# A change to a kernel

A Trainium2 kernel in Tile. Each change is traced through the code before it is run; then its result is given, and at the end why.

## The inputs

From the reference program:

~~~python
kernel_name = 'mk_gnn_preln_d1_gnn_r8_719f78'
~~~

The reference program's inputs, by name, type and shape:

~~~text
x: float32 [12500, 128]
src: int32 [212500]
dst: int32 [212500]
edge_attr_128: float32 [212500, 128]
edge_weight1: float32 [212500, 1]
L0_gnn_Wq: float32 [128, 128]
L0_gnn_bq: float32 [128]
L0_gnn_Wk: float32 [128, 128]
L0_gnn_bk: float32 [128]
L0_gnn_Wv: float32 [128, 128]
L0_gnn_bv: float32 [128]
L0_gnn_Wo: float32 [128, 128]
L0_gnn_bo: float32 [128]
L0_gnn_lam: float32 []
~~~

## The kernel

This version passes the check below. Parts that the changes do not touch are left out, as marked.

~~~python
from contextlib import ExitStack
import concourse.bass as bass
import concourse.tile as tile
from concourse import mybir
from concourse._compat import with_exitstack
F32 = mybir.dt.float32
BF = mybir.dt.bfloat16
I32 = mybir.dt.int32
AF = mybir.ActivationFunctionType
ALU = mybir.AluOpType
AX = mybir.AxisListType
PSUM = bass.MemoryType.PSUM
DRAM = bass.MemoryType.DRAM
HEADS = 8
# ... lines 15 to 20 left out
def general_path(ctx: ExitStack, tc: tile.TileContext, x, src, dst, edge_attr,
                              edge_weight, Wq, bq, Wk, bk, Wv, bv, Wo, bo, lam, out):
    nc = tc.nc
    N, F = x.shape
    E = src.shape[0]
    P = 128
    NH = -(-N // P)
    NREST = N - (NH - 1) * P
    NPART, NFIN = 14, 7
# ... lines 30 to 32 left out
    B = 4
# ... lines 34 to 52 left out
    nc.vector.tensor_scalar(ident_hi, ident, float(P), None, op0=ALU.mult)
# ... lines 54 to 57 left out
    slots = consts.tile([P, P], BF, name="slots")
    nc.gpsimd.iota(slots, pattern=[[1, P]], base=0, channel_multiplier=0,
                   allow_small_or_imprecise_dtypes=True)
# ... lines 61 to 69 left out
    def node_rows(t, lo, hi):
        return t[lo * P:hi * P, :].rearrange("(h p) f -> p h f", p=P)
    nc.vector.memset(x_sb[:, NH - 1, :], 0.0)
    for lo in range(0, NH, NPART):
        hi = min(lo + NPART, NH - 1)
        nc.sync.dma_start(x_sb[:, lo:hi, :], node_rows(x, lo, hi))
# ... lines 76 to 87 left out
    with tc.tile_pool(name="wload", bufs=2) as wload, \
            tc.tile_pool(name="wps", bufs=2, space=PSUM) as wps:
        for w, to in ((Wq, wqv[:, 0, :]), (Wv, wqv[:, 1, :]), (Wk, wk), (Wo, wo)):
            w_in = wload.tile([P, F], F32, name="w_in")
            nc.sync.dma_start(w_in, w)
            w_ps = wps.tile([P, F], F32, name="w_ps")
            nc.tensor.transpose(w_ps, w_in, ident)
            nc.scalar.copy(to, w_ps)
# ... lines 96 to 105 left out
    with tc.tile_pool(name="prep", bufs=1) as prep:
# ... lines 107 to 135 left out
    with tc.tile_pool(name="node", bufs=2) as node, \
            tc.tile_pool(name="node_ps", bufs=2, space=PSUM) as node_ps, \
            tc.tile_pool(name="hist", bufs=4) as hist, \
            tc.tile_pool(name="hist_ps", bufs=1, space=PSUM) as hist_ps:
        for lo in range(0, NH, NPART):
# ... lines 141 to 149 left out
            for i in range(NPART):
# ... lines 151 to 153 left out
                h_ps = node_ps.tile([P, P], F32, name="h_ps")
                nc.tensor.transpose(h_ps, h, ident)
                hT = node.tile([P, P], F32, name="hT", bufs=3)
                nc.scalar.activation(hT, h_ps, AF.Relu)
                qv_ps = node_ps.tile([P, 2, F], F32, name="qv_ps")
                nc.tensor.matmul(qv_ps, ones, bqv, start=True, stop=False)
                nc.tensor.matmul(qv_ps, hT, wqv, start=False, stop=True)
                nc.scalar.copy(q_sb[:, i, :], qv_ps[:, 0, :])
                nc.scalar.copy(v_sb[:, lo + i, :], qv_ps[:, 1, :])
# ... lines 163 to 176 left out
        before = hist.tile([P, 1], F32, name="before", bufs=1)
        nc.vector.tensor_copy(before, before_ps)
        nc.vector.tensor_scalar(end, upto, before, None, op0=ALU.add)
        nc.vector.tensor_sub(start, end, degree)
    def to_rows(pool, at, shape, name):
        p = shape[0]
        a = pool.tile([P] + shape[1:], I32, name=name + "_a")
        b = pool.tile([P] + shape[1:], I32, name=name + "_b")
        c = pool.tile([P] + shape[1:], I32, name=name + "_c")
        nc.vector.tensor_scalar(a[:p], at, P - 1, 4, op0=ALU.bitwise_and, op1=ALU.logical_shift_left)
        nc.vector.tensor_scalar(b[:p], at, 7, C - 1, op0=ALU.logical_shift_right, op1=ALU.bitwise_and)
        nc.vector.tensor_scalar(c[:p], at, 11, 11, op0=ALU.logical_shift_right,
                                op1=ALU.logical_shift_left)
        nc.vector.tensor_tensor(a[:p], a[:p], b[:p], op=ALU.bitwise_or)
        nc.vector.tensor_tensor(a[:p], a[:p], c[:p], op=ALU.bitwise_or)
        return a
    with tc.tile_pool(name="work", bufs=3) as work, \
            tc.tile_pool(name="tables", bufs=3) as tables, \
            tc.tile_pool(name="edge_ps", bufs=1, space=PSUM) as edge_ps:
        whole = edge_attr[:J * P, :].rearrange("(p j) f -> p j f", p=P)
        table = start
        for j, nb, p in groups:
            ea = work.tile([P, B, F], F32, name="ea", bufs=4)
# ... lines 200 to 203 left out
            qq = work.tile([P, B, 2, F], F32, name="qq", bufs=4)
# ... lines 205 to 209 left out
            oh_lo, oh_hi = one_hots(work, j, nb, p)
# ... lines 211 to 221 left out
            loT = work.tile([P, B, P], F32, name="loT", bufs=2)
            nc.scalar.copy(loT[:, :nb, :p], loT_ps[:, :nb, :p])
            first_ps = edge_ps.tile([P, B, NH], F32, name="first_ps")
            nexts = tables.tile([P, B, NH], F32, name="nexts")
            at = work.tile([P, 2, B], F32, name="at")
            for b in range(nb):
# ... lines 228 to 230 left out
                same = work.tile([P, P], F32, name="same", bufs=2)
# ... lines 232 to 235 left out
            for b in range(nb):
                own = work.tile([P, NH], F32, name="own", bufs=2)
# ... lines 238 to 240 left out
            place = work.tile([P, B], I32, name="place")
            nc.vector.tensor_add(place[:p, :nb], at[:p, 0, :nb], at[:p, 1, :nb])
            row = to_rows(work, place[:p, :nb], [p, nb], "row")
# ... lines 244 to 246 left out
            eT = work.tile([P, B, P], F32, name="eT", bufs=2)
            nc.scalar.copy(eT[:, :nb, :p], eT_ps[:, :nb, :p])
            k_ps = edge_ps.tile([P, B, F], F32, name="k_ps", bufs=2)
            nc.tensor.matmul(k_ps[:p, :nb, :], ones[:, :p], bk_row[:, :nb, :], start=True, stop=False)
            for b in range(nb):
                nc.tensor.matmul(k_ps[:p, b, :], eT[:, b, :p], wk, start=False, stop=(b == nb - 1))
            prod = work.tile([P, B, 3, F], F32, name="prod", bufs=2)
            nc.vector.tensor_mul(prod[:p, :nb, 0:2, :], qq[:p, :nb, :, :],
                                 k_ps[:p, :nb, None, :].to_broadcast([p, nb, 2, F]))
            nc.vector.tensor_mul(prod[:p, :nb, 2, :], qq[:p, :nb, 0, :], qq[:p, :nb, 1, :])
            line = work.tile([P, B, R], F32, name="line")
# ... lines 258 to 260 left out
            nc.scalar.copy(line[:p, :nb, ATT], att[:p, j:j + nb])
            nc.scalar.copy(line[:p, :nb, DST:],
# ... lines 263 to 270 left out
    W = 512
    NB = W // P
    lists = ordered.rearrange("(g s e c) r -> s e g (c r)", g=4, s=NS, e=P)
    kept = states.rearrange("(g s e c) r -> s e g c r", g=4, s=NS, e=P)
    with tc.tile_pool(name="scan", bufs=2) as scan, \
            tc.tile_pool(name="scan_ps", bufs=2, space=PSUM) as scan_ps, \
            tc.tile_pool(name="back_ps", bufs=2, space=PSUM) as back_ps:
        last_d, last_m, last_den, last_num = None, None, None, None
        for s in range(NS):
            ls = scan.tile([P, 4, C, R], F32, name="ls", bufs=3)
            nc.sync.dma_start(ls.rearrange("p g c r -> p g (c r)"), lists[s])
            for c0 in range(0, C, NB):
# ... lines 283 to 302 left out
                else:
                    nc.scalar.copy(d[:, 0:1], last_d)
                    nc.scalar.copy(m[:, 0:1], last_m)
                nc.scalar.copy(d[:, 1:], d_ps)
# ... lines 307 to 330 left out
                for i, t in enumerate((m[:, 1:], den, num)):
# ... lines 332 to 335 left out
                    nc.scalar.copy(ts[:, :, :, i, :].rearrange("p g b r -> p b g r"), t_ps)
                nc.sync.dma_start(kept[s, :, :, c0:c0 + NB, :].rearrange("e g c r -> e g (c r)"),
                                  ts.rearrange("p g b i r -> p g (b i r)"))
    with tc.tile_pool(name="ends", bufs=1) as ends, \
            tc.tile_pool(name="fin", bufs=2) as fin, \
            tc.tile_pool(name="fin_ps", bufs=2, space=PSUM) as fin_ps:
# ... lines 342 to 344 left out
        some = ends.tile([P, NH], F32, name="some")
        nc.vector.tensor_scalar(some, degree, 0.0, None, op0=ALU.is_gt)
# ... lines 347 to 355 left out
        rows = to_rows(ends, spot, [P, 4, NH], "rows")
        for lo in range(0, NH, NFIN):
            st = fin.tile([P, NFIN, 4, 3 * R], F32, name="st", bufs=3)
            for i in range(NFIN):
                for g in range(4):
                    nc.gpsimd.indirect_dma_start(
                        out=st[:, i, g, :], out_offset=None, in_=states,
                        in_offset=bass.IndirectOffsetOnAxis(ap=rows[:, g, lo + i:lo + i + 1], axis=0))
# ... lines 364 to 399 left out
            for i in range(0, NFIN, B):
# ... lines 401 to 404 left out
                hT = fin.tile([P, B, P], F32, name="hT")
                nc.scalar.copy(hT[:, :nb], h_ps[:, :nb])
                o_ps = fin_ps.tile([P, B, F], F32, name="o_ps")
                nc.tensor.matmul(o_ps[:, :nb, :], ones, bo_row[:, :nb, :], start=True, stop=False)
                for b in range(nb):
                    nc.tensor.matmul(o_ps[:, b, :], hT[:, b, :], wo, start=False, stop=(b == nb - 1))
                o = fin.tile([P, B, F], F32, name="o")
                nc.scalar.copy(o[:, :nb], o_ps[:, :nb])
# ... lines 413 to 415 left out
            hi = min(lo + NFIN, NH - 1)
            nc.sync.dma_start(node_rows(out, lo, hi), y[:, :hi - lo, :])
# ... lines 418 to 420 left out
def ordered_path(ctx: ExitStack, tc: tile.TileContext, flag, x, src, dst, edge_attr, edge_weight,
                 Wq, bq, Wk, bk, Wv, bv, Wo, bo, lam, out):
    nc = tc.nc
    N, F = x.shape
    E = src.shape[0]
    P = 128
    NI = -(-N // P)
    NP = P * NI
    BE, JN = 512, 4
    NB = -(-E // BE)
    S = 5
    T = (NB + S - 1) // S
    G = T - 1
    RB = 4
    RW = NB // RB
    RC = RB * BE
    EL = E - (NB - 1) * BE
    assert S * G + 1 == NB and NB % RB == 0 and EL % JN == 0
    W = 42
    K3 = 3 * W
    H3 = 3 * HEADS
    R = S * H3
    HEAD = 64
    NU, CU = NI // 2, 7
# ... lines 445 to 454 left out
        of = parts_of(u)
        t = -(-(UN * (u + 1) + NEAR - START * of[0]) // RATE)
        return t + 2 if len(of) == 1 and t < T else None
    def first_use(g):
        lo, hi = g * JN * P, (g + 1) * JN * P
        return min((t for t in range(G) for s in range(S)
                    if START * s + RATE * t - NEAR < hi and START * s + RATE * t + NEAR + W > lo),
# ... lines 462 to 475 left out
    FB = HEAD + BE
    far_d = dram.tile([(NB + 1) * FB], BF, name="far_d")
    sums = [dram.tile([NP, 2, 2 * H3], F32, name=f"sums{i}") for i in range(S)]
    pinned = {}
    def pin(inst):
        engine = str(inst.ins.engine)
        if engine in pinned:
            tc.add_manual_dep(inst.ins, pinned[engine], mybir.DependencyInfo(
                mybir.DependencyClass.NoSync, mybir.DependencyReason.DATA), reason="in order")
        pinned[engine] = inst.ins.name
        return inst
    consts = ctx.enter_context(tc.tile_pool(name="consts", bufs=1))
    jp = consts.tile([P, P], I32, name="jp")
    pin(nc.gpsimd.iota(jp, pattern=[[1, P]], base=0, channel_multiplier=-1))
    ident = consts.tile([P, P], F32, name="ident")
    pin(nc.vector.tensor_scalar(ident, jp, 0.0, None, op0=ALU.is_equal))
# ... lines 492 to 500 left out
    pin(nc.gpsimd.iota(threes, pattern=[[3, W]], base=0, channel_multiplier=-1,
                   allow_small_or_imprecise_dtypes=True))
    nc.vector.tensor_scalar(threes, threes, 0.0, None, op0=ALU.is_le)
    nc.vector.tensor_reduce(third, threes, AX.X, ALU.add)
    before = consts.tile([P, 1], F32, name="before")
# ... lines 506 to 519 left out
    blank = jp.bitcast(F32)[:, :2 * 2 * H3]
# ... lines 521 to 528 left out
    for to in ends_t:
# ... lines 530 to 536 left out
    ends_ab = consts.tile([P, REST * JN, 2, 2 * H3], F32, name="ends_ab")
# ... lines 538 to 543 left out
    gath = edges.enter_context(tc.tile_pool(name="gath", bufs=QQ))
    load = edges.enter_context(tc.tile_pool(name="load", bufs=2))
    sources = {}
    def load_sources(t, of=slice(0, S)):
# ... lines 548 to 559 left out
        lo = t if t < G else t - 1
        return lo, slice(0, S * G) if t < G else slice(1, S * G + 1)
    def fetch(t):
        if t >= T:
            return
        at, part = block_rows(t)
# ... lines 566 to 570 left out
        if t % 2 == 0:
# ... lines 572 to 574 left out
            of = bass.AP(far_d.tensor, far_d.offset + lo, [[G * FB, S], [0, H3], [1, n * FB]])
            pin(nc.sync.dma_start(fars[t // 2][:, :n].rearrange("r b f -> r (b f)"), of))
        far = fars[t // 2][:, t % 2]
        to = [mybir.EngineType.SP] if t < G - 1 else [mybir.EngineType.SP, mybir.EngineType.Activation]
# ... lines 579 to 585 left out
    def fetch_rows(t, of=range(S)):
# ... lines 587 to 610 left out
    def gather(g, held=None):
        if g < end:
            qq = qqs[g] = firsts[g] if g < FIRST else gath.tile([P, JN, F], F32, name="qq")
            for j in range(JN):
                rows = pin(nc.gpsimd.indirect_dma_start(
# ... lines 616 to 619 left out
                if held is not None:
                    tc.add_manual_dep(rows.ins, held, mybir.DependencyInfo(
# ... lines 622 to 633 left out
        at = s * G * BE
# ... lines 635 to 645 left out
    def gather_few():
        rows = gath.tile([P, JN, F], F32, name="qq")[:2 * EL]
        few["q"], few["ea"] = rows[:EL, 0:2, :], rows[:EL, 2, :]
        pin(nc.sync.dma_start(few["ea"], edge_attr[end * BE:, :]))
        pin(nc.gpsimd.indirect_dma_start(
            out=rows[:, 0, :], out_offset=None, in_=q_table,
            in_offset=bass.IndirectOffsetOnAxis(ap=few["i"], axis=0)))
        return rows
    def part_few(rows):
        pin(nc.sync.dma_start(rows[:EL, 1, :], rows[EL:, 0, :]))
# ... lines 656 to 658 left out
        to = to.rearrange("p (u k) f -> p u (k f)", k=2)
# ... lines 660 to 677 left out
        pin(nc.scalar.activation(of, sq, AF.Sqrt, bias=eps, scale=1.0 / F))
# ... lines 679 to 682 left out
    with tc.tile_pool(name="prep", bufs=1) as prep, \
            tc.tile_pool(name="node", bufs=2) as node, \
            tc.tile_pool(name="prep_ps", bufs=2, space=PSUM) as prep_ps, \
            tc.tile_pool(name="node_ps", bufs=3, space=PSUM) as node_ps:
# ... lines 687 to 702 left out
        def load_x(of):
            for g, n in of:
                n = len(range(g * JN, min(NI, (g + n) * JN)))
                nodes_in(xq[:, g * JN:g * JN + n, :], g * 2, n // 2, nc.sync)
        load_x(runs[:1])
        load_sources(0, slice(1, S))
        pin(nc.sync.dma_start(w_in[:, 0, :], Wq))
        load_x(runs[1:2])
        load_x(runs[2:8])
        load_sources(1)
        load_x(runs[8:])
# ... lines 714 to 736 left out
        def turn_edges(of, to, which=range(RB)):
# ... lines 738 to 747 left out
            return prep.tile([P, RC], BF, name="of", tag="of")[:RW]
        due = places.bitcast(F32)
        pin(nc.gpsimd.iota(due, pattern=[[RATE, T], [START, S]], base=0, channel_multiplier=0,
                           allow_small_or_imprecise_dtypes=True))
        def near_due():
            offset = prep.tile([1, T, S], F32, name="offset", tag="terms")
# ... lines 754 to 759 left out
        def cast_dst():
            pin(nc.scalar.copy(dst_f, dst_r))
# ... lines 762 to 782 left out
        def store_far():
            rows = far_d[:NB * FB].rearrange("(r a e) -> r a e", a=RB, e=FB)
            pin(nc.sync.dma_start(rows[:, :, HEAD:], got["cuts"].rearrange("r (a e) -> r a e", a=RB)))
            pin(nc.sync.dma_start(rows[:, :, :HEAD], got["heads"]))
# ... lines 787 to 789 left out
        def turn_w(i, to):
            w_ps = prep_ps.tile([P, F], F32, name="t_ps")
            pin(nc.tensor.transpose(w_ps, w_in[:, i, :], ident))
            pin(nc.scalar.copy(to, w_ps))
# ... lines 794 to 812 left out
        def turn_h(p):
            n = len(tiles_of(p))
            h_ps = node_ps.tile([P, JN, P], F32, name="h_ps")
            for b, i in enumerate(tiles_of(p)):
                pin(nc.tensor.transpose(h_ps[:, b, :], xq[:, i, :], ident))
            hT = hTs[p] = node.tile([P, JN, P], F32, name="hT", bufs=2)
            pin(nc.scalar.copy(hT[:, :n], h_ps[:, :n]))
        def nodes_q(p):
            n, g = len(tiles_of(p)), order[p]
            q_ps = node_ps.tile([P, JN, F], F32, name="q_ps")
# ... lines 823 to 833 left out
        def term_1(i):
            q3s[i] = node.tile([P, JN, 3, F], BF, name="q3", bufs=2)
            pin(nc.scalar.copy(q3s[i][:, :, 0, :], q_of(i)))
        def term_2(i):
            rest = rests[i] = prep_ps.tile([P, JN, F], F32, name="t_ps")
            pin(nc.tensor.matmul(rest, ident, q_of(i), start=True, stop=False))
            pin(nc.tensor.matmul(rest, minus_b, q3s[i][:, :, 0, :], start=False, stop=True))
            pin(nc.scalar.copy(q3s[i][:, :, 1, :], rest))
# ... lines 842 to 848 left out
        raw["hT"], raw["q"] = {}, {}
        def raw_measure(lo, hi, g):
# ... lines 851 to 854 left out
            if g == hi - 1:
                n = (hi - lo) * JN
                of, by = [raw[k][:, lo:hi, :].rearrange("p g j -> p (g j)") for k in ("inv", "shift")]
# ... lines 858 to 862 left out
        def raw_turn(g):
            h_ps = node_ps.tile([P, JN, P], F32, name="h_ps")
            for j in range(JN):
                pin(nc.tensor.transpose(h_ps[:, j, :], qqs[g][:, j, :], ident))
            hT = raw["hT"][g] = node.tile([P, JN, P], F32, name="hT", bufs=2)
            pin(nc.scalar.copy(hT, h_ps))
        def raw_product(g):
            q_ps = raw["q"][g] = node_ps.tile([P, JN, F], F32, name="q_ps")
            for j in range(JN):
                pin(nc.tensor.matmul(q_ps[:, j, :], raw["hT"][g][:, j, :], wq, start=(j == 0),
# ... lines 873 to 881 left out
        def beside(turn, *of):
            side.setdefault(turn, []).append(of)
# ... lines 884 to 892 left out
        for lo, turn in ((0, 7), (4, 11), (8, 15), (12, 20)):
            for g in range(lo, lo + 4):
                beside(turn + g - lo, raw_measure, lo, lo + 4, g)
            beside(turn + 4, raw_root)
            beside(turn + 5, raw_invert)
# ... lines 898 to 902 left out
        def aside(turn):
            for of in side.pop(turn, []):
# ... lines 905 to 910 left out
        def measure(n):
            for at in range(done[0], min(done[0] + n, NI)):
                lo, hi = parts[0]
                if at == lo:
                    now["tiles"] = node.tile([P, 20, 6], F32, name="stats", bufs=1)
                pin(nc.vector.bn_stats(now["tiles"][:, at - lo, :], row_of(at)))
                if at == hi - 1:
                    measured.append(sum_up(node, now["tiles"][:, :hi - lo], hi - lo, inv[:, lo:hi], shift[:, lo:hi]))
# ... lines 919 to 928 left out
        for g in range(-2, GN):
# ... lines 930 to 940 left out
            for of in range(RAW):
                turn = (5 * of - 30) // 4
                if max(turn, -2) == g:
# ... lines 944 to 950 left out
        for turn in range(GN, GN + 2):
            aside(turn)
        assert not side
    fin = ctx.enter_context(tc.tile_pool(name="fin", bufs=2))
    def unit_in(to, u):
        to = to.rearrange("p k f -> p (k f)")
# ... lines 957 to 964 left out
    def scores_of(ab, score):
        den, num = ab[:, :, 0, 0:H3], ab[:, :, 0, H3:]
        pin(nc.vector.tensor_scalar(den, den, 1e-30, None, op0=ALU.max))
        pin(nc.vector.reciprocal(den, den))
        pin(nc.vector.tensor_mul(num, num, den))
        pin(nc.vector.tensor_reduce(score, num.rearrange("p n (i h) -> p n h i", i=3), AX.X, ALU.add))
    class Nodes:
        def __init__(self, of):
            self.of = of
            self.n = 2 * len(of)
            self.h = self.hT = None
        def load_x(self, to=None):
            self.x = fin.tile([P, JN, F], F32, name="x_in", bufs=5) if to is None else to
            for i, u in enumerate(self.of):
                unit_in(self.x[:, 2 * i:2 * i + 2, :], u)
        def load_sums(self, to=None, more=None):
            self.ab = fin.tile([P, JN, 2, 2 * H3], F32, name="ab", bufs=3) if to is None else to
            for i, u in enumerate(self.of):
                both = slice(2 * i, 2 * i + 2)
                pin(nc.sync.dma_start(self.ab[:, both].rearrange("p k i c -> p k (i c)"),
                                      sums[parts_of(u)[0]][u * UN:(u + 1) * UN].rearrange(
                                          "(p k) i c -> p k (i c)", p=P)))
        def load_last(self, to, q, which):
            of = [u for u in self.of if len(parts_of(u)) > which]
            if of:
                s, i = parts_of(of[0])[which], self.of.index(of[0])
                assert all(parts_of(u)[which] == s for u in of) and of == self.of[i:i + len(of)]
                pin(q.dma_start(
                    to[:, 2 * i:2 * (i + len(of))].rearrange("p (u k) i c -> p u (k i c)", k=2),
                    sums[s][of[0] * UN:(of[0] + len(of)) * UN].rearrange(
                        "(u p k) i c -> p u (k i c)", p=P, k=2)))
        def normalize(self, lo, hi):
            if lo == 0 and self.h is None:
                self.h = fin.tile([P, JN, F], F32, name="h", bufs=4)
            for b in range(lo, min(hi, self.n)):
                n = column(2 * self.of[b // 2] + b % 2)
                pin(nc.scalar.activation(self.h[:, b, :], self.x[:, b, :], AF.Relu,
                                         bias=shift[:, n:n + 1], scale=inv[:, n:n + 1]))
        def scores(self):
            n = self.n
# ... lines 1005 to 1016 stand in the diff
            if bias is not None:
                self.begin_product(to, bias)
            for b in range(self.n):
                pin(nc.tensor.matmul(to[:, b, :], self.hT[:, b, :], w, start=False,
                                     stop=(b == self.n - 1)))
        def project_v(self, to):
            self.held = to
            self.product(to, bv3, wv)
        def keep_v(self, to):
            self.product(to, bv3, wv)
            self.held = self.h[:, :self.n]
            pin(nc.scalar.copy(self.held, to[:, :self.n]))
        def weigh(self, to):
            pin(nc.vector.tensor_mul(
                self.h[:, :self.n, :].rearrange("p n (h d) -> p (n h) d", d=DIM),
                to[:, :self.n, :].rearrange("p n (h d) -> p (n h) d", d=DIM),
                self.score[:, :self.n, :].rearrange("p n h -> p (n h)")[:, :, None]
                .to_broadcast([P, self.n * HEADS, DIM])))
        def project_o(self, to, begun=False):
            n = self.n
            self.product(to, None if begun else bo3, wo)
            o = self.h[:, :n]
            self.held = to
            pin(nc.scalar.activation(o, to[:, :n], AF.Copy, scale=SLOPE))
        def add_x(self, engine):
            n, to = self.n, self.held
            o, y = self.h[:, :n], self.x[:, :n]
            large = to[:, :n] if engine is nc.vector else o
            pin(nc.vector.tensor_max(large, o, to[:, :n]))
            pin(engine.tensor_add(y, large, y))
        def store(self, q=nc.sync):
            for i, u in enumerate(self.of):
                y = self.x[:, 2 * i:2 * i + 2, :].rearrange("p k f -> p (k f)")
                if u < NU - 1:
                    pin(q.dma_start(units(out, u, 1, F)[:, 0, :], y))
                else:
                    pin(q.dma_start(out[u * UN:, :].rearrange("(p k) f -> p (k f)", k=2),
                                    y[:LAST, :]))
    pairs, todo = {}, sorted((stored_at(u), u) for u in range(NU) if stored_at(u) is not None)
    for t in range(0, T - 1, 2):
        if len(todo) > 1 and todo[1][0] <= t:
            pairs[t] = Nodes([todo.pop(0)[1], todo.pop(0)[1]])
    rest, left = [], sorted([u for _, u in todo] + [u for u in range(NU) if stored_at(u) is None])
    while left:
        n = 2 if len(left) > 1 and left[1] == left[0] + 1 else 1
        rest.append(Nodes(left[:n]))
        left = left[n:]
    rest.sort(key=lambda of: -of.n)
    with tc.tile_pool(name="work", bufs=2) as work, \
            tc.tile_pool(name="scan", bufs=2) as scan, \
            tc.tile_pool(name="ps", bufs=1, space=PSUM) as ps:
        ks, eTs, qds, q_ps, lTs = {}, {}, {}, {}, {}
        def turn(g):
            eT_ps = ps.tile([P, JN, P], F32, name="eT_ps", bufs=1)
            for j in range(JN):
                pin(nc.tensor.transpose(eT_ps[:, j, :], eas[g][:, j * F:(j + 1) * F], ident))
            eT = work.tile([P, JN, P], F32, name="eT", bufs=3)
            pin(nc.scalar.copy(eT, eT_ps))
            eTs[g] = eT
        def project(g):
            k_ps = ks[g] = ps.tile([P, JN, F], F32, name="k_ps", bufs=2)
            for j in range(JN):
                pin(nc.tensor.matmul(k_ps[:, j, :], eTs[g][:, j, :], wk, start=(j == 0), stop=False))
            pin(nc.tensor.matmul(k_ps, ones3, bk3, start=False, stop=True))
            del eTs[g]
        def spread_q(g):
            s, d = g % S, st[g // S]
            qd_ps = q_ps[g] = ps.tile([P, JN, F], F32, name="qd_ps", bufs=2)
            for j in range(JN):
                pin(nc.tensor.matmul(qd_ps[:, j, :], ohs[g][:, j * P:(j + 1) * P],
                                     d["win"][:, s, :], start=(j == 0), stop=(j == JN - 1)))
            qds[g] = work.tile([P, JN, F], F32, name="qd")
            pin(nc.scalar.copy(qds[g], qd_ps))
            del ohs[g]
        def logits(g):
            s, t = g % S, g // S
            if s == 0:
                lTs[t] = scan.tile([P, JN, S, H3], F32, name="lT", bufs=4)
            prod = work.tile([P, JN, 3, F], F32, name="prod", bufs=1)
# ... lines 1096 to 1103 left out
        assert len(rest) <= REST
# ... lines 1105 to 1112 left out
        def small(shape, name):
            return ps.tile(shape, F32, name=name, tag="small", bufs=3)
        l_end = scan.tile([R, HEAD], F32, name="l_end", bufs=1)
        nc.vector.memset(l_end, 0.0)
        def turn_logits(t):
            l_ps = small([R, P, JN], "l_ps")
# ... lines 1119 to 1122 left out
        def turn_head(t):
            n = HEAD // JN
            h_ps = small([R, n, JN], "h_ps")
# ... lines 1126 to 1129 left out
            if t == 0:
                l_few = scan.tile([R, HEAD], F32, name="l_few", bufs=1)
                pin(nc.scalar.copy(l_few, st[t]["l_head"]))
                pin(nc.sync.dma_start(l_end[:R - H3, :], l_few[H3:, :]))
        def logits_few():
            eT_ps = small([P, EL], "few_ps")
            pin(nc.tensor.transpose(eT_ps, few["ea"], ident[:EL, :EL]))
            eT = scan.tile([P, EL], F32, name="few_eT", bufs=1)
            pin(nc.scalar.copy(eT, eT_ps))
            k_ps = small([EL, F], "few_ps")
            pin(nc.tensor.matmul(k_ps, ones3[:, :EL], b3[:, 1, :], start=True, stop=False))
            pin(nc.tensor.matmul(k_ps, eT, wk, start=False, stop=True))
            prod = work.tile([P, JN, 3, F], F32, name="prod", bufs=1)[:EL, 0]
            for i in range(2):
                pin(nc.vector.tensor_mul(prod[:, 2 * i, :], few["q"][:, i, :], k_ps))
            pin(nc.vector.tensor_mul(prod[:, 1, :], few["q"][:, 0, :], few["q"][:, 1, :]))
            l = scan.tile([EL, H3], F32, name="few_l", bufs=1)
            pin(nc.vector.tensor_reduce(l, prod.rearrange("p i (h d) -> p (i h) d", d=DIM), AX.X,
                                        ALU.add))
            l_ps = small([H3, EL], "few_ps")
            pin(nc.tensor.transpose(l_ps, l, ident[:EL, :EL]))
            lT = scan.tile([H3, EL], F32, name="few_lT", bufs=1)
            pin(nc.scalar.copy(lT, l_ps))
            pin(nc.sync.dma_start(l_end[R - H3:, :EL], lT))
        def scan_here(t):
# ... lines 1155 to 1159 left out
            pin(nc.scalar.copy(last["u"], u[:, BE - 1:]))
# ... lines 1161 to 1189 left out
        def turn_max(t):
            d = st[t]
            if t == G:
                d["mT"] = small([HEAD, R], "m_ps")
                pin(nc.tensor.transpose(d["mT"], d["m"], ident[:R, :R]))
                return
            m_ps = d["mT"] = small([P, JN, R], "m_ps")
            for j in range(JN):
                pin(nc.tensor.transpose(m_ps[:, j, :], d["m"][:, j::JN], ident[:R, :R]))
        def powers(t):
            d = st[t]
            if t < G:
                mT = d["mT"].rearrange("p j (s c) -> p j s c", s=S)
                back = work.tile([P, JN, S, 2, H3], F32, name="back")
# ... lines 1204 to 1209 left out
            else:
                back = fin.tile([P, JN, F], F32, name="x_in", bufs=5).rearrange("p j f -> p (j f)")
                back = back[:HEAD, :S * 2 * H3].rearrange("p (s i c) -> p s i c", s=S, i=2)
# ... lines 1213 to 1215 left out
        def weigh_powers(t):
            back = st[t]["weigh"]
            if t == G:
                pin(nc.vector.tensor_mul(back[:, :, 1, :], back[:, :, 0, :],
                                         att_g[:, :, None].to_broadcast([HEAD, S, H3])))
                return
            at, part = block_rows(t)
            att = st[t].get("att", att_t[:, part, :].rearrange("p (s b) j -> p j s b", b=G)[:, :, :, at:at + 1])
            pin(nc.vector.tensor_mul(back[:, :, :, 1, :], back[:, :, :, 0, :],
                                     att.to_broadcast([P, JN, S, H3])))
        def select(t):
            at, part = block_rows(t)
            of = rel_d[part].rearrange("(s b) (j p) -> s b j p", b=G, j=JN)[:, at, :, :]
            if t == G:
                pin(nc.sync.dma_start(ends_t[3][1:, :].rearrange("s (j p) -> s j p", j=JN), of[:, :, :HP]))
            else:
                pin(nc.sync.dma_start(ends_t[t % 2 if t < G - 1 else 2][1:, :], of))
        def show_ends(t):
            sel = st[t]["sel"] = work.tile([P, JN, S, W], F32, name="sel", bufs=3)
            if t == G:
                of = sel[:HEAD, 0]
                d = small([HEAD, S, W], "d_ps")
                pin(nc.tensor.matmul(d.rearrange("p s w -> p (s w)"), ends_t[3],
                                     shows_g.rearrange("k s w -> k (s w)"), start=True, stop=True))
                pin(nc.scalar.activation(of, d, AF.Abs))
                pin(nc.scalar.activation(of, of, AF.Relu, bias=1.0, scale=-1.0))
                return
            for i in range(0, JN, 2):
                bank = small([P, JN * F], "d_ps")
                d = bank[:, :2 * S * W].rearrange("p (j s w) -> p j s w", j=2, s=S)
                pin(nc.tensor.matmul(bank[:, :2 * S * W], ends_t[t % 2 if t < G - 1 else 2],
                                     shows[:, i:i + 2].rearrange("k j s w -> k (j s w)"),
                                     start=True, stop=True))
                if i and t < G - 3:
                    at, part = block_rows(t)
                    att = bank[:, 2 * S * W:2 * S * W + JN * S].rearrange("p (j s) -> p j s", j=JN)
                    st[t]["att"] = att[:, :, :, None]
                    pin(nc.tensor.matmul(att, ident, att_t[:, part, :].rearrange("p (s b) j -> p j s b", b=G)
# ... lines 1254 to 1276 stand in the diff
                                         d["back"][j][:n, s].rearrange("p i c -> p (i c)"),
                                         start=(s == 0 and j == 0), stop=(s == S - 1 and j == js - 1)))
            pin(copy(rows[:W, :S], w_ps))
            d["rows"] = [rows[:W, s, :] for s in range(S)]
        def put_rows(t, of=range(S), q=nc.sync):
            for s in of:
                first = 1 if t == 0 and s > 0 else 0
                upto = 1 if t == T - 1 and s < S - 1 else W
                pin(q.dma_start(
                    sums[s][first:NP][bass.ds(base_v[t][s], upto - first), t % 2, :],
                    st[t]["rows"][s][first:upto, :]))
            if S - 1 in of:
                del st[t], base_v[t]
        def later(f, t, *more):
            if 0 <= t < T:
                f(t, *more)
        def nodes_before(t, s):
            new, old = pairs.get(t - t % 2), pairs.get(t - t % 2 - 2)
            if new and t % 2 == 1 and s == 4:
                new.project_v(small([P, JN, F], "node_ps"))
            if t == G - 1 and s == 4:
                new.keep_v(small([P, JN, F], "node_ps"))
            if old and t % 2 == 0 and s == 4:
                old.project_o(small([P, JN, F], "node_ps"))
        def nodes_between(t, s):
            new, old = pairs.get(t - t % 2), pairs.get(t - t % 2 - 2)
            even = t % 2 == 0
            if new and even and s == 0:
                new.load_x()
            if new and even and s == 2:
                new.normalize(0, 2 if t < G - 1 else 4)
            if new and even and s == 3:
                new.load_sums()
                if t < G - 1:
                    new.normalize(2, 4)
                else:
                    new.turn(small([P, JN, P], "node_ps"))
            if new and not even and s == 0:
                new.scores()
            if new and not even and s == 1:
                new.turn(small([P, JN, P], "node_ps"))
            if new and not even and s == 4:
                new.weigh(new.held)
            if old and even and s == (1 if t < T else 2):
                old.turn(small([P, JN, P], "node_ps"))
            if old and even and s == 4:
                old.add_x(nc.vector)
            if old and not even and s == 0:
                old.store()
        starts = (0, 1, 3, 4, 6)
        assert len(rest) <= len(starts)
        late, turned = {}, {2: (0, 1), 5: (2, 3), 7: (4,)}
        def halves(n=2):
            return [gath.tile([P, JN, F], F32, name="qq") for _ in range(n)]
        def begin_rest(at):
            if at in turned:
                late.update(zip(turned[at], halves(len(turned[at]))))
            for r, (of, begin) in enumerate(zip(rest, starts)):
                if at == begin:
                    to, of.h = halves()
                    of.load_x(to)
                if at == begin + 2:
                    of.normalize(0, 4)
                if at == begin + 3:
                    of.hT = late[r]
                    of.turn(small([P, JN, P], "node_ps"))
                if at == begin + 4:
                    of.keep_v(small([P, JN, F], "node_ps"))
            if at == 6:
                for of in rest:
                    of.more = None
                    two = [i for i, u in enumerate(of.of) if len(parts_of(u)) > 1]
                    if two:
                        of.both = slice(2 * two[0], 2 * two[-1] + 2)
                        more = gath.tile([P, JN, F], F32, name="qq").rearrange("p j f -> p (j f)")
                        of.more = more[:, :of.n * 4 * H3].rearrange(
                            "p (k i c) -> p k i c", k=of.n, i=2)
                        of.load_last(of.more, nc.sync, 1)
        parts_q = {}
        def load_q(g):
            n = min(JN, NI - g * JN)
            of = parts_q[g] = work.tile([P, JN, F], F32, name="q_in", bufs=1)[:, :n]
            pin(nc.sync.dma_start(of.rearrange("p (u k) f -> p u (k f)", k=2),
                                  units(q_table, g * 2, n // 2, F)))
        def first_term(g):
            of = parts_q[g]
            n = of.shape[1]
            q3 = work.tile([P, JN, 3, F], BF, name="q3", bufs=1)[:, :n]
            pin(nc.scalar.copy(q3[:, :, 0, :], of))
            parts_q[g] = of, q3
        def other_terms(g):
            of, q3 = parts_q[g]
            n = of.shape[1]
            rest = small([P, JN, F], "rest_ps")[:, :n]
            parts_q[g] = of, q3, rest
            pin(nc.tensor.matmul(rest, ident, of, start=True, stop=False))
            pin(nc.tensor.matmul(rest, minus_b, q3[:, :, 0, :], start=False, stop=True))
            pin(nc.scalar.copy(q3[:, :, 1, :], rest))
        def third_term(g):
            of, q3, rest = parts_q[g]
            pin(nc.vector.tensor_sub(q3[:, :, 2, :], rest, q3[:, :, 1, :]))
        def put_terms(g):
            of, q3, rest = parts_q.pop(g)
# ... lines 1380 to 1414 left out
        def raw_turn(g):
            if SOON <= g < RAW:
                h_ps = small([P, JN, P], "node_ps")
                for j in range(JN):
                    pin(nc.tensor.transpose(h_ps[:, j, :], qqs[g][:, j, :], ident))
                raw_hT[g] = fin.tile([P, JN, P], F32, name="hT")
                pin(nc.scalar.copy(raw_hT[g], h_ps))
        def raw_product(g):
            if SOON <= g < RAW:
                q_ps = raw_q[g] = small([P, JN, F], "node_ps")
# ... lines 1425 to 1441 left out
        def sorted_in():
            bad_ps = small([1, P], "bad_ps")
# ... lines 1444 to 1470 left out
        turn(0)
        project(0)
        spread_q(0)
        turn(1)
        raw_rectify(SOON)
        for g in range(end):
# ... lines 1477 to 1481 left out
            if s == 1:
                load_sources(t + IDX)
            if g + 2 < end:
                turn(g + 2)
            fetch_edges(g + EDGES)
            one_hots(g + 3)
            if g + 1 < end:
                project(g + 1)
                behind[g + 1, 0] = pinned[products]
                spread_q(g + 1)
            logits(g)
            if s == 0:
                later(turn_head, t - 1)
                later(scan_here, t - 2)
                if t > 1:
                    scan_head(t - 1)
                later(select, t - 2)
            elif s == 1:
                later(scan_back, t - 2)
                if t == 3:
                    part_few(rows_few)
                elif t == 4:
                    logits_few()
            elif s == 2:
                later(turn_max, t - 2)
                later(powers, t - 2)
                fetch(t + 2)
                if t == G - 1:
                    turn_logits(t - 1)
                    scan_on(t - 1)
            elif s == 3:
                later(show_ends, t - 2)
                if t < G - 1:
                    later(weigh_powers, t - 2)
            elif t < G - 1:
                later(to_rows, t - 2)
# ... lines 1518 to 1527 stand in the diff
                later(put_rows, t - 3, [0, 1] if s == 0 else [s + 1])
            if t == G - 1:
                if s < 3:
                    select(G - 2 + s)
                if s == 2:
                    show_ends(G - 2)
                elif s == 4:
                    show_ends(G - 1)
            behind[g + 1, 2] = pinned[products]
            raw_last(g - 3)
            raw_add(g + SOON - 2)
            raw_product(g + SOON - 1)
            raw_turn(g + SOON)
            if SOON <= g + SOON + 1 < RAW:
                raw_rectify(g + SOON + 1)
            if g < end - 1:
                nodes_between(t, s)
            terms_between(t, s)
            if 0 < g <= S + 1:
                load_bounds(g - 1)
            if s == 4 and 10 <= t < 10 + JN:
                load_att(t - 10)
            if g == 7:
                show()
            elif 0 <= g - 21 < len(tests):
                tests[g - 21]()
            begin_rest(g - (end - DRAIN))
            if g < S:
                of = [u for u in range(NU) if g in parts_of(u)]
                pin(nc.scalar.dma_start(
                    sums[g][of[0] * UN:(of[0] + len(of)) * UN].rearrange(
# ... lines 1559 to 1578 stand in the diff
        last_pair.weigh(last_pair.held)
        to_rows(G - 2)
        put_rows(G - 2)
        to_rows(G)
        put_rows(G, q=nc.scalar)
        to_rows(G - 1, nc.vector.tensor_copy)
        put_rows(G - 1, range(3))
        put_rows(G - 1, range(3, S), nc.scalar)
# ... lines 1587 to 1593 stand in the diff
        leaving.store(nc.scalar)
        last_pair.add_x(nc.vector)
        last_pair.store(nc.scalar)
        places_o = [ps.tile([P, JN, F], F32, name="eT_ps", bufs=1)]
        for r in range(2):
            places_o += [ps.tile([P, JN, F], F32, name=name, bufs=2) for name in ("k_ps", "qd_ps")]
        for r, of in enumerate(rest):
            of.load_last(ends_ab[:, r * JN:r * JN + of.n], nc.sync, 0)
            of.begin_product(places_o[r], bo3)
        score = scan.tile([P, len(rest) * JN, HEADS], F32, name="end_score", bufs=1)
        def join(r, engine):
            ab, more = ends_ab[:, r * JN:r * JN + rest[r].n], rest[r].more
            halves_of(ab, engine)
            if more is not None:
                to = ab[:, rest[r].both, 0, :]
                pin(engine.tensor_add(to, to, more[:, rest[r].both, 0, :]))
        def begin_end(r):
            of = rest[r]
            if r < 2:
                join(r, nc.vector)
            of.score = score[:, r * JN:(r + 1) * JN]
            scores_of(ends_ab[:, r * JN:r * JN + of.n], of.score[:, :of.n])
            of.weigh(of.held)
            of.turn(small([P, JN, P], "node_ps"))
        def leave(r, q=nc.sync):
            rest[r].add_x(nc.gpsimd if r < 2 else nc.vector)
            rest[r].store(q)
# ... lines 1621 to 1631 stand in the diff
        rest[-1].project_o(places_o[-1], begun=True)
        leave(len(rest) - 2, nc.scalar)
        leave(len(rest) - 1)
@with_exitstack
def kernel_body(ctx: ExitStack, tc: tile.TileContext, x, src, dst, edge_attr,
                              edge_weight, Wq, bq, Wk, bk, Wv, bv, Wo, bo, lam, out):
    nc = tc.nc
    given = (x, src, dst, edge_attr, edge_weight, Wq, bq, Wk, bk, Wv, bv, Wo, bo, lam, out)
    flags = ctx.enter_context(tc.tile_pool(name="flags", bufs=1))
    flag = flags.tile([1, 1], I32, name="flag")
    ordered_path(tc, flag, *given)
    other = nc.values_load(flag[0:1, 0:1], min_val=0, max_val=1)
    with tc.If(other != 0):
        general_path(tc, *given)
_INS = ['x', 'src', 'dst', 'edge_attr_128', 'edge_weight1', 'L0_gnn_Wq', 'L0_gnn_bq', 'L0_gnn_Wk',
        'L0_gnn_bk', 'L0_gnn_Wv', 'L0_gnn_bv', 'L0_gnn_Wo', 'L0_gnn_bo', 'L0_gnn_lam']
_OUTS = [((12500, 128), 'float32')]
def kernel(**inputs):
    import numpy as _np
    import concourse.bacc as _bacc
    import concourse.tile as _tile
    from concourse import mybir as _mybir
    from concourse.bass_utils import run_bass_kernel_spmd as _run
    nc = _bacc.Bacc("TRN2", target_bir_lowering=False, num_devices=1)
    arrays, args = {}, []
    for name in _INS:
        a = _np.ascontiguousarray(inputs[name])
        arrays[f"in_{name}_dram"] = a
        args.append(nc.dram_tensor(f"in_{name}_dram", a.shape, _mybir.dt.from_np(a.dtype), kind="ExternalInput").ap())
    for i, (shape, dtype) in enumerate(_OUTS):
        dt = _mybir.dt.from_np(_np.dtype(dtype))
        args.append(nc.dram_tensor(f"out_{i}_dram", shape, dt, kind="ExternalOutput").ap())
    with _tile.TileContext(nc) as tc:
        kernel_body(tc, *args)
    r = _run(nc, [arrays], core_ids=[0])
    got = tuple(r.results[0][f"out_{i}_dram"] for i in range(len(_OUTS)))
    return got[0]
~~~

## The check

Each version is built for the chip and then run in the instruction-level simulator with its race detector on. The run must end, and the outputs must be finite and agree with the reference within bounds. A version can fail by a data race, a semaphore race, a deadlock, NaN or inf, wrong values, a read of memory that it has not written, or a refusal by the build. The simulator fills memory that was never written with NaN and refuses most reads of bytes that still belong to an earlier tile. Tile gives a tile its slot at its first write; tiles of one tag take their slots in the order in which the code first writes them, while other ready work may be reordered; a deadlock over slots is found when the kernel is built.

## Change 1, to the kernel above

~~~diff
--- before.py
+++ after.py
@@ -1005,12 +1005,12 @@
             score = self.score = fin.tile([P, JN, HEADS], F32, name="score")
             halves_of(self.ab[:, :n], nc.vector)
             scores_of(self.ab[:, :n], score[:, :n])
-        def turn(self, to):
+        def turn(self, to, copy=nc.scalar.copy):
             for b in range(self.n):
                 pin(nc.tensor.transpose(to[:, b, :], self.h[:, b, :], ident))
             if self.hT is None:
                 self.hT = fin.tile([P, JN, P], F32, name="hT")
-            pin(nc.scalar.copy(self.hT[:, :self.n], to[:, :self.n]))
+            pin(copy(self.hT[:, :self.n], to[:, :self.n]))
         def begin_product(self, to, bias):
             pin(nc.tensor.matmul(to[:, :self.n, :], ones3, bias[:, :self.n, :], start=True, stop=False))
         def product(self, to, bias, w):
@@ -1254,23 +1254,27 @@
                                          [:, :, :, at], start=True, stop=True))
                 pin(nc.scalar.activation(sel[:, i:i + 2], d, AF.Abs))
             pin(nc.scalar.activation(sel, sel, AF.Relu, bias=1.0, scale=-1.0))
-        def to_rows(t, copy=nc.scalar.copy):
+        def to_rows(t, copy=nc.scalar.copy, of=((0, 3), (3, S))):
             d = st[t]
             n, js = (P, JN) if t < G else (HEAD, 1)
-            rows = work.tile([P, S, 2 * H3], F32, name="rows", bufs=3)
             if t < G - 2:
-                w_ps = small([3 * W, S, 2 * H3], "w_ps")
-                for lo, hi in ((0, 3), (3, S)):
+                if of[0][0] == 0:
+                    d["place"] = work.tile([P, S, 2 * H3], F32, name="rows", bufs=3), \
+                        small([3 * W, S, 2 * H3], "w_ps")
+                rows, w_ps = d["place"]
+                for lo, hi in of:
                     for j in range(JN):
                         pin(nc.tensor.matmul(w_ps[:(hi - lo) * W, lo:hi].rearrange("p s c -> p (s c)"),
                                              d["sel"][:n, j, lo:hi, :].rearrange("p s w -> p (s w)"),
                                              d["back"][j][:n, lo:hi].rearrange("p s i c -> p (s i c)"),
                                              start=(j == 0), stop=(j == JN - 1)))
-                for lo, hi in ((0, 3), (3, S)):
+                for lo, hi in of:
                     pin(nc.scalar.copy(rows[:(hi - lo) * W, lo:hi], w_ps[:(hi - lo) * W, lo:hi]))
                 d["rows"] = [rows[s % 3 * W:(s % 3 + 1) * W, s, :] for s in range(S)]
                 return
-            w_ps = small([W, S, 2 * H3], "w_ps")
+            rows = work.tile([P, S, 2 * H3], F32, name="rows", bufs=3)
+            w_ps = ps.tile([P, JN, F], F32, name="qd_ps" if t == G else "k_ps", bufs=2)
+            w_ps = w_ps.rearrange("p j f -> p (j f)")[:W, :S * 2 * H3].rearrange("p (s c) -> p s c", s=S)
             for s in range(S):
                 for j in range(js):
                     pin(nc.tensor.matmul(w_ps[:, s, :], d["sel"][:n, j, s, :],
@@ -1518,10 +1522,8 @@
                 later(turn_logits, t - 1)
             else:
                 turn_logits(G - 1)
-                pairs[G - 1].keep_v(small([P, JN, F], "node_ps"))
                 weigh_powers(G - 3)
                 scan_on(G - 1)
-                to_rows(G - 3)
             ahead, k = (t + 2, s - 3) if s > 2 else (t + 1, s + 2)
             fetch_rows(ahead, [k])
             if s < S - 1:
@@ -1559,20 +1561,23 @@
                         "(n p) i c -> p n (i c)", p=P),
                     blank[:, None, :].to_broadcast([P, 2 * len(of), 2 * 2 * H3])))
         leaving, last_pair = pairs[G - 3], pairs[G - 1]
-        put_rows(G - 3)
         scan_head(G - 1, st[G - 1]["l"][:, :HEAD])
+        last_pair.keep_v(ps.tile([P, JN, F], F32, name="qd_ps", bufs=2))
+        show_ends(G)
         scan_back(G - 2)
         turn_max(G - 2)
-        show_ends(G)
+        to_rows(G - 3, of=((0, 3),))
         scan_on(G)
         scan_back(G - 1)
         powers(G - 2)
         scan_back(G)
         turn_max(G - 1)
         turn_max(G)
-        weigh_powers(G - 2)
         powers(G)
         powers(G - 1)
+        to_rows(G - 3, of=((3, S),))
+        put_rows(G - 3)
+        weigh_powers(G - 2)
         weigh_powers(G)
         weigh_powers(G - 1)
         last_pair.scores()
@@ -1587,7 +1592,7 @@
         for of in rest:
             if of.more is not None:
                 halves_of(of.more[:, of.both], nc.gpsimd)
-        last_pair.turn(small([P, JN, P], "node_ps"))
+        last_pair.turn(small([P, JN, P], "node_ps"), nc.vector.tensor_copy)
         leaving.project_o(small([P, JN, F], "node_ps"))
         last_pair.project_o(small([P, JN, F], "node_ps"))
         leaving.add_x(nc.vector)
@@ -1621,11 +1626,12 @@
         for r in range(2, len(rest)):
             join(r, nc.gpsimd)
         begin_end(0)
-        for r in range(1, len(rest) - 1):
+        rest[0].project_o(places_o[0], begun=True)
+        begin_end(1)
+        for r in range(2, len(rest) - 1):
             begin_end(r)
             rest[r - 1].project_o(places_o[r - 1], begun=True)
-            if r > 1:
-                leave(r - 2)
+            leave(r - 2)
         rest[-2].project_o(places_o[-2], begun=True)
         begin_end(len(rest) - 1)
         leave(len(rest) - 3)
~~~

### Trace

1. The diff hunk by hunk.
 - `Nodes.turn`: gains `copy=nc.scalar.copy`, which evacuates the PSUM transpose into `self.hT`.
 - `to_rows`: gains `of`. For `t < G - 2` the pair (`rows`, `w_ps`) is kept in `d["place"]`, made when `of[0][0] == 0`. For `t >= G - 2`, `w_ps` moves from tag "small" to a `k_ps` or `qd_ps` bank, viewed as [42, 5, 48].
 - Main loop, `t == G - 1`, `s == 4`: `pairs[G - 1].keep_v(...)` and `to_rows(G - 3)` leave.
 - Tail: `keep_v` now takes a `qd_ps` bank; `show_ends(G)` moves above `scan_back(G - 2)`; `to_rows(G - 3)` is split, half before `scan_on(G)` and half after `powers(G - 1)`; `put_rows(G - 3)` and `weigh_powers(G - 2)` move down.
 - `last_pair.turn` uses `nc.vector.tensor_copy`.
 - Final loop: `rest[0].project_o` moves ahead of `begin_end(1)`.

2. `turn` with a vector copy: source PSUM fp32, destination SBUF fp32. The Trainium skill's PSUM page lets VectorE read PSUM, so the operands are legal. The other callers keep the default.

3. `to_rows` for `t >= G - 2`. The bank tile is [128, 4, 128] fp32, 2048 bytes per partition. The view takes 5*48 = 240 columns, 960 bytes, on 42 partitions. One start at `s == 0 and j == 0` and one stop at the end form a single group in that bank, as in the old form. Tags in `ps`: `eT_ps` 1, `k_ps` 2, `qd_ps` 2, `small` 3, together 8 banks. That space closes.

4. `d["place"]`: the call with `((0, 3),)` has `of[0][0] == 0` and makes the pair; the call with `((3, S),)` finds it. The first writes partitions 0..125 of columns 0..2, the second partitions 0..83 of columns 3..4. `put_rows(G - 3)` comes after both and reads only those. The second group's start in the same bank clears written-bits of the first, but the first group is already complete and gets no further accumulation, so its data stays. No value fault here.

5. Slots of "sel". `show_ends` writes `work.tile([P, JN, S, W], F32, name="sel", bufs=3)`. At `t == G - 1` the calls are: s=2, `show_ends(G - 2)`; s=3, `later(show_ends, t - 2)`, that is G-3; s=4, `show_ends(G - 1)`. Their readers are `to_rows(G - 2)`, `to_rows(G - 3)` and `to_rows(G - 1)`. After the loop three sel tiles are therefore live: G-2, G-3, G-1. All three slots are taken.

6. Question: which slot does `show_ends(G)` get? Formerly `to_rows(G - 3)` stood in the loop, ahead of it, so sel(G-3) was free. Now `show_ends(G)` precedes every remaining reader. Its first write is `pin(nc.scalar.activation(of, d, AF.Abs))` on ScalarE. `to_rows(G - 2)` and `to_rows(G - 1)` stand even later, so the earliest release is sel(G-3), after the last matmul of `to_rows(G - 3, of=((3, S),))`, which reads `d["sel"][:n, j, lo:hi, :]`. A tile's release covers all its accessors, so the first half alone does not suffice.
 A slot wait on later code is not by itself a cycle, since those matmuls are on TensorE and could run ahead of the ScalarE write. It has to be seen what holds them.

7. TensorE order is fixed by `pin`. After the `show_ends(G)` matmul come the transposes of `turn_max(G - 2)`, the first half of `to_rows(G - 3)`, then `turn_max(G - 1)`, `turn_max(G)`, and only then the second half. The "small" tag has `bufs=3`, with first writes in this order among the printed ones:
 - d_ps(G): read by the Abs, which is waiting for a sel slot, so it is held.
 - m_ps(G-2): held until `powers(G - 2)`.
 - w_ps(G-3): held until the ScalarE copy of the second half.
 - m_ps(G-1): needs a slot.
 - m_ps(G): needs another slot.
 With d_ps(G) and w_ps(G-3) stuck, one slot remains for m_ps(G-2), m_ps(G-1) and m_ps(G) in turn.

8. Can that one slot cycle through? The body of `powers` is left out past its `back` tile, so its engine is not printed. If it writes on ScalarE with `pin`, it queues behind the blocked Abs and m_ps(G-2) never leaves. If it runs elsewhere, m_ps(G-2) may leave and m_ps(G-1) enter. Then m_ps(G) needs `powers(G - 1)` to finish, and that needs a `back` slot: `work.tile([P, JN, S, 2, H3], F32, name="back")` in a pool of `bufs=2`. back(G-3) and back(G-2) occupy both. back(G-3) is released only after the second half of `to_rows(G - 3)`, and back(G-2) after `to_rows(G - 2)`, later still. So m_ps(G-1) stays, and `turn_max(G)` gets no bank under either reading.

9. The cycle is then: Abs of `show_ends(G)` waits for sel(G-3); sel(G-3) waits for the second-half matmuls; these stand, by `pin`, behind `turn_max(G)`; `turn_max(G)` waits for a "small" bank; that bank waits on d_ps(G), read by the same Abs, or on a holder that cannot leave. Reordering other ready work does not open it, since each engine's order is pinned and first writes of a tag follow code order. Unseen uses of "small" in `scan_head` or elsewhere could only add holders.

10. Remaining places. `weigh_powers(G - 3)` stays in the loop before the split `to_rows`, so back(G-3) is filled before its first read. `keep_v` writes a full `qd_ps` bank and copies it to `self.h`, freeing it. In the final loop, `project_o(places_o[0])` still follows `begin_end(0)`, and `leave(0)` follows `project_o` of rest 0 and 1; the set of calls is the same. `places_o` and the tail's `to_rows` share the `k_ps` and `qd_ps` tags with their evacuations earlier in code.

11. Weighing: the bank moves, the split pair and the vector copy hold. The fault met first is the early `show_ends(G)`, a fourth sel tile in three slots, together with the late second half of `to_rows(G - 3)`. It does not depend on timing. The forecast is that slot allocation finds a deadlock when the kernel is built, before any values are computed.

Verdict before the run: it deadlocks (chance of passing: 4 in 100).

### Result

The version deadlocked.

~~~text
DeadlockException: Deadlock detected!
Tile sel_26485 (needed by I-26488, InstActivation from kernel.py::1240) is waiting for a slot of tag 'sel' (without tag= or offset=, a tile's tag is its name) of pool 'work' (bufs=3); all of that tag's slots are held by sel_26395, sel_26430, sel_26467.
Tile m_ps_26520 (needed by I-26521, InstMatmult from kernel.py::1194) is waiting for a slot of tag 'small' of pool 'ps' (bufs=3); all of that tag's slots are held by d_ps_26486, m_ps_26515, w_ps_26498.
Tile back_26524 (needed by I-26525, InstTensorTensor from kernel.py::1206) is waiting for a slot of tag 'back' (without tag= or offset=, a tile's tag is its name) of pool 'work' (bufs=2); all of that tag's slots are held by back_26383, back_26510.
If the tiles on a line above must be live at the same time, raise bufs= for their tag or give some of them another tag.
  line 1670, in kernel: with _tile.TileContext(nc) as tc:
~~~

## Trying a fix

Steps 5 to 9 hold: sel_26485 is `show_ends(G)`'s fourth sel; m_ps_26520 finds d_ps_26486, m_ps_26515 and w_ps_26498 in "small"; back_26524 waits likewise. `show_ends(G)` must follow `to_rows(G - 3, of=((3, S),))`; moving it keeps the split and all counts.

~~~diff
--- before.py
+++ after.py
@@ -1564,5 +1564,4 @@
         scan_head(G - 1, st[G - 1]["l"][:, :HEAD])
         last_pair.keep_v(ps.tile([P, JN, F], F32, name="qd_ps", bufs=2))
-        show_ends(G)
         scan_back(G - 2)
         turn_max(G - 2)
@@ -1577,4 +1576,5 @@
         powers(G - 1)
         to_rows(G - 3, of=((3, S),))
+        show_ends(G)
         put_rows(G - 3)
         weigh_powers(G - 2)
~~~

The second-half matmuls now wait on nothing from `show_ends(G)`. m_ps(G) takes the bank that `powers(G - 2)` frees, the matmuls release sel(G-3) and back(G-3), and the Abs and `powers(G - 1)` go on. d_ps(G) follows in "small" once m_ps(G) or w_ps(G-3) is read. No space is added. The remaining risk is a pinned order in left-out lines of the scans or `powers`, or a later fault the deadlock hid; it looks small. Chance of passing: 86 in 100.

The patched version passed the check.

The pass confirms that with `show_ends(G)` moved no slot cycle remains; the patched version was not run on a chip. The patch cures the fault and keeps the split, but gives up the early selection. "must follow" is too strong: an unsplit `to_rows(G - 3)`, all its matmuls ahead of its ScalarE copies and ahead of `turn_max(G)` on TensorE, would also free sel(G-3). That `powers(G - 2)` frees m_ps(G)'s bank rests on left-out lines.

## Why change 1 failed

A slot returns only after all accessors of its tile, and pinned instructions cannot overtake on their engine. The order comes from `pin`, and the message shows the full tags. Before the change, `to_rows(G - 3)` stood whole in the loop, so the matmuls that free sel(G-3) came before the matmul of `show_ends(G)` and every later `turn_max` of the tail.

On a chip. The build stops while the instructions are being ordered, so no program exists and nothing reaches a chip.

The trace in hindsight. The forecast was right. Steps 6 to 9 decided it: a fourth sel tile for three slots, the pinned second half, "small" full, "back" full. Step 8 left open which engine `powers` uses, its body being partly left out; back_26524's InstTensorTensor and the held back_26510 fit its second reading, in which m_ps(G-2) leaves and m_ps(G-1) stays. Steps 7 and 9 left unseen uses of "small" open; the holder list names only d_ps, m_ps and w_ps. The bank moves, the split pair and the vector copy, which step 11 judged sound, are all in the patched version, which passed; no run tested any of them alone.

To carry over. When a consumer is split or moved later, or a producer moved earlier, in a kernel whose engine order is pinned, list each tag's live tiles at the next first write, and check that the instructions freeing a slot do not stand, on their engine, behind one that needs that slot, or behind one that waits, through any chain of slots and data, on the write that needs it.
